# Finishing the last FFN block tile by tile: merged final down-projections, per-tile layer norm and per-tile stores

A Trainium2 kernel in raw Bass, reviewed for correctness before it was run.

## The reference

~~~python
import numpy as np
import jax
import jax.numpy as jnp
def _softmax(x, axis=-1):
    return jax.nn.softmax(x, axis=axis)
def _gelu(x):
    return jax.nn.gelu(x, approximate=True)
def _silu(x):
    return jax.nn.silu(x)
def _sigmoid(x):
    return jax.nn.sigmoid(x)
def _layernorm(x, axis=-1, eps=1e-05):
    m = jnp.mean(x, axis=axis, keepdims=True)
    v = jnp.var(x, axis=axis, keepdims=True)
    return (x - m) / jnp.sqrt(v + eps)
def _scatter_add(tgt, idx, src, axis=0):
    return tgt.at[idx].add(src)
def _segment_sum(src, seg, n):
    return jax.ops.segment_sum(src, seg, n)
kernel_name = 'mk_sandwich_d1_jaxref_r4_d9494c'
def setup_inputs(seed: int=0):
    np.random.seed(seed)
    _w = jnp.asarray
    def _L0_attn_setup():
        import jax, jax.numpy as jnp
        import numpy as np
        B, S, D = (8, 512, 256)
        EPS = 1e-07
        def _loc_weights(steps):
            idx = jnp.arange(steps)
            location = jnp.abs(idx[None, :] - idx[:, None]).astype(jnp.float32)
            lw = 1.0 / (location + EPS) * (location != 0).astype(jnp.float32)
            return lw
        key = jax.random.key(seed)
        kx, kw = jax.random.split(key)
        x = jax.random.normal(kx, (B, S, D), dtype=jnp.float32)
        limit = float(np.sqrt(6.0 / (D + D)))
        W = jax.random.uniform(kw, (D, D), dtype=jnp.float32, minval=-limit, maxval=limit)
        b = jnp.zeros((D,), dtype=jnp.float32)
        return {'x': x, 'W': W, 'b': b}
    _L0_attn_in = _L0_attn_setup()
    def _L0_ffn_setup():
        import jax, jax.numpy as jnp
        import numpy as np
        B, T, H = (8, 512, 256)
        F = 1024
        E = 8
        TOP_K = 2
        key = jax.random.key(seed)
        ks = jax.random.split(key, 6)
        s_h = 1.0 / np.sqrt(H)
        s_f = 1.0 / np.sqrt(F)
        return {'hidden_states': jax.random.normal(ks[0], (B, T, H), dtype=jnp.float32), 'gate_w': jax.random.uniform(ks[1], (H, E), minval=-s_h, maxval=s_h, dtype=jnp.float32), 'w1': jax.random.uniform(ks[2], (E, H, F), minval=-s_h, maxval=s_h, dtype=jnp.float32), 'b1': jax.random.uniform(ks[3], (E, F), minval=-s_h, maxval=s_h, dtype=jnp.float32), 'w2': jax.random.uniform(ks[4], (E, F, H), minval=-s_f, maxval=s_f, dtype=jnp.float32), 'b2': jax.random.uniform(ks[5], (E, H), minval=-s_f, maxval=s_f, dtype=jnp.float32)}
    _L0_ffn_in = _L0_ffn_setup()
    _d = {'L0_attn_x': _L0_attn_in['x'], 'L0_attn_W': _L0_attn_in['W'], 'L0_attn_b': _L0_attn_in['b'], 'L0_ffn_gate_w': _L0_ffn_in['gate_w'], 'L0_ffn_w1': _L0_ffn_in['w1'], 'L0_ffn_b1': _L0_ffn_in['b1'], 'L0_ffn_w2': _L0_ffn_in['w2'], 'L0_ffn_b2': _L0_ffn_in['b2']}
    _x0 = _d['L0_attn_x']
    _d['L0_attn_x'] = jax.random.normal(jax.random.fold_in(jax.random.key(seed), 1), (1, 4096, 256), dtype=_x0.dtype)
    del _x0
    return _d
def reference(L0_attn_x, L0_attn_W, L0_attn_b, L0_ffn_gate_w, L0_ffn_w1, L0_ffn_b1, L0_ffn_w2, L0_ffn_b2):
    def _L0_attn_ref(x, W, b):
        import jax, jax.numpy as jnp
        import numpy as np
        B, S, D = (8, 512, 256)
        EPS = 1e-07
        def _loc_weights(steps):
            idx = jnp.arange(steps)
            location = jnp.abs(idx[None, :] - idx[:, None]).astype(jnp.float32)
            lw = 1.0 / (location + EPS) * (location != 0).astype(jnp.float32)
            return lw
        steps = x.shape[1]
        x_tran = jnp.matmul(x, W) + b
        weights = jnp.einsum('bsd,btd->bst', x_tran, x)
        lw = _loc_weights(steps)
        weights = jnp.exp(jnp.tanh(weights * lw))
        off_diag = 1.0 - jnp.eye(steps, dtype=weights.dtype)
        weights = weights * off_diag
        weights = weights / (jnp.sum(weights, axis=-1, keepdims=True) + EPS)
        return jnp.matmul(weights, x)
    def _L0_ffn_ref(hidden_states, gate_w, w1, b1, w2, b2):
        import jax, jax.numpy as jnp
        import numpy as np
        B, T, H = (8, 512, 256)
        F = 1024
        E = 8
        TOP_K = 2
        b, t, h = hidden_states.shape
        seq_rep = hidden_states.mean(axis=1)
        router_logits = seq_rep @ gate_w
        probs = jax.nn.softmax(router_logits.astype(jnp.float32), axis=-1)
        top_w, top_i = jax.lax.top_k(probs, TOP_K)
        top_w = top_w / top_w.sum(axis=-1, keepdims=True)
        top_w = top_w.astype(hidden_states.dtype)
        combine = jnp.zeros((b, E), dtype=hidden_states.dtype)
        combine = combine.at[jnp.arange(b)[:, None], top_i].set(top_w)
        out = jnp.zeros_like(hidden_states)
        for e in range(E):
            hmid = jax.nn.gelu(jnp.einsum('bth,hf->btf', hidden_states, w1[e]) + b1[e], approximate=False)
            y = jnp.einsum('btf,fh->bth', hmid, w2[e]) + b2[e]
            out = out + combine[:, e][:, None, None] * y
        return out
    x = L0_attn_x
    x = x + _layernorm(_L0_attn_ref(_layernorm(x, axis=-1), L0_attn_W, L0_attn_b), axis=-1)
    x = x + _layernorm(_L0_ffn_ref(_layernorm(x, axis=-1), L0_ffn_gate_w, L0_ffn_w1, L0_ffn_b1, L0_ffn_w2, L0_ffn_b2), axis=-1)
    return x
_drawn_inputs = setup_inputs
def setup_inputs(seed=0):
    import zlib
    import numpy as np
    out = dict(_drawn_inputs(seed))
    spreads = {'L0_attn_b': (0.0, 0.474)}
    factors = {}
    for name, (base, spread) in spreads.items():
        noise = np.random.default_rng([zlib.crc32(name.encode()), seed]).standard_normal(out[name].shape)
        drawn = base * np.exp(spread * noise) if base else spread * noise
        out[name] = jnp.asarray(drawn.astype(out[name].dtype))
    for name, factor in factors.items():
        out[name] = (out[name] * factor).astype(out[name].dtype)
    return out
~~~

## The kernel before

This version passed the check below.

Parts that the change does not touch are left out, as marked.

~~~python
from contextlib import ExitStack
import concourse.bass as bass
from concourse import mybir
ALU = mybir.AluOpType
ACT = mybir.ActivationFunctionType
AX_X = mybir.AxisListType.X
F32 = mybir.dt.float32
F16 = mybir.dt.float16
I32 = mybir.dt.int32
P = 128
EPS_LN = 1e-5
EPS_W = 1e-7
WSCALE = 16.0
TOP = 2
WARM = 64
def program(nc, x_d, W_d, b_d, gate_d, w1_d, b1_d, w2_d, b2_d, out_d):
    _, S, D = x_d.shape
    E, _, F = w1_d.shape
    KD = D // P
    NT = S // P
    IB = 512
    TB = IB // P
    NB = S // IB
    NP = NT // 2
    BLK = KD * IB
    VW = 2 * D + 2
    VLO = D + 2
    LWOFF = S - 1
    LWW = 2 * S - P
    LW0 = LWOFF - (IB - 1)
    LWCUT = (LW0, LW0 + LWW // 4, LWW)
    LC = 2 * S // P
    FT = F // P
    FP = FT // 2
    NQ = TOP * FP
    FC = 2 * P
    LWA = max(LWW, NQ * (KD * FC + 2 * D))
    PF = 3 * NB + 2
    EC = 9 + 2 * TB
    with ExitStack() as ctx:
        def sb(name, shape, dt=F32):
            return ctx.enter_context(nc.sbuf_tensor(name, shape, dt))
        def sem(name):
            return ctx.enter_context(nc.semaphore(name))
# ... lines 45 to 101 left out
        sc = ctx.enter_context(nc.psum_tensor("sc", [P, 2, 2, IB], F32))
        acc = ctx.enter_context(nc.psum_tensor("acc", [P, TB, 512], F32))
# ... lines 104 to 193 left out
        lflat = nc.dram_tensor("lflat", [1, 2 * S], F32, kind="Internal").ap()
        block = ctx.enter_context(nc.Block())
        @block.sync
        def _(sp):
            xv = x_d[0].rearrange("(g t p) d -> g p t d", t=TB, p=P)
            def load_x(g, landed):
                sp.dma_start(xres[:, TB * g:TB * g + TB, :], xv[g]).then_inc(landed, 16)
            def load_lw(part, c0, c1):
                sp.dma_start(lw[:, c0:c1], bass.AP(lflat.tensor, c0, [[1, P], [1, c1 - c0]])).then_inc(lw_in[part], 16)
            load_x(0, x_in[0])
            sp.dma_start(Wf[:, :, :], W_d.rearrange("(k p) n -> p k n", p=P)).then_inc(w_in, 16)
            load_x(1, x_in[1])
            sp.wait_ge(ltoe_ok, 1)
            sp.dma_start(lflat.rearrange("a (p c) -> (a p) c", p=P), ltoe[:, 3, :]).then_inc(lflat_out, 16)
            load_x(2, x_in[2])
            sp.wait_ge(lflat_out, 16)
            load_lw(0, LWCUT[0], LWCUT[1])
            load_x(3, x_in[3])
            for g in range(4, NB):
                load_x(g, xrest_in)
            load_lw(1, LWCUT[1], LWCUT[2])
            load_lw(2, 0, LWCUT[0])
            for e in range(TOP):
                sp.wait_ge(route_ok, e + 1)
                ex = sp.value_load(eidx[0:1, e:e + 1], min_val=0, max_val=E - 1)
                for f in range(FP):
                    q = e * FP + f
                    sp.dma_start(w1f[:, q], w1_d[bass.ds(ex, 1), :, f * FC:(f + 1) * FC]
                                 .rearrange("a (k p) f -> p (a k) f", p=P)).then_inc(w1_in[q], 16)
                    sp.dma_start(w2f[:, q], w2_d[bass.ds(ex, 1), f * FC:(f + 1) * FC, :]
                                 .rearrange("a (s p) d -> p (a s) d", p=P)).then_inc(w2_in[q], 16)
            ov = out_d[0].rearrange("(g t p) d -> g p t d", t=TB, p=P)
            for g in range(NB - 1):
                sp.wait_ge(fin_ok, g + 1)
                sp.dma_start(ov[g], xres[:, TB * g:TB * g + TB, :]).then_inc(store_ok, 16)
            for i, ts in enumerate(halves):
                sp.wait_ge(fin_ok, NB + i)
                sp.dma_start(ov[NB - 1][:, ts, :], xres[:, NT - TB + ts.start:NT - TB + ts.stop, :]).then_inc(store_ok, 16)
            sp.wait_ge(store_ok, 16 * (NB + 1))
        @block.gpsimd
        def _(pool):
            pool.iota(ltoe[:, 0, :], [[1, LC]], base=-LWOFF, channel_multiplier=LC,
                      allow_small_or_imprecise_dtypes=True).then_inc(iota_ok, 1)
            pool.memset(half[:, :], -0.5).then_inc(consts, 1)
            pool.memset(ident[:, :], 0.0).then_inc(consts, 1)
            pool.memset(identf[:, :], 0.0).then_inc(consts, 1)
            pool.wait_ge(consts, 3)
            for m in (ident, identf):
                pool.affine_select(out=m[:, :], in_=m[:, :], compare_op=ALU.not_equal, fill=1.0, base=0,
                                   pattern=[[-1, P]], channel_multiplier=1).then_inc(ident_ok, 1)
            pool.memset(vmat[:, :].rearrange("p (t w) -> p t w", w=VW)[:, :, D:D + 2], 1.0).then_inc(ones_col, 1)
            pool.memset(ones[:, :], 1.0).then_inc(consts, 1)
            pool.memset(tcol[:, :], 1.0 / S).then_inc(consts, 1)
            pool.memset(hsum[:, :], 0.0).then_inc(consts, 1)
            pool.iota(rev[:, :], [[-1, E]], base=E, channel_multiplier=0,
                      allow_small_or_imprecise_dtypes=True).then_inc(consts, 1)
            def power(n, u):
                pool.wait_ge(var_ok, n + 1)
                pool.tensor_tensor(rstd[:, u, :], vtmp[:, u, :], half[:, 0:TB], ALU.pow).then_inc(rstd_ok, 1)
            def ln_x(g, u):
                power(g, u)
                pool.wait_ge(vh_ok, g + 1)
                pool.tensor_tensor(vblock(g, VLO, D), xn_f[:, u], vblock(g, 0, D),
                                   ALU.subtract).then_inc(vl_ok, 1)
            power(0, 0)
            ln_x(1, 1)
            with pool.Fori(1, NB // 2) as m:
                for u in range(2):
                    ln_x(2 * m + u, u)
            pool.wait_ge(vh_ok, NB)
            def rebuild_xn(b):
                pool.wait_ge(vl_ok, NB)
                pool.tensor_tensor(xdiag, vblock(b, 0, D), vblock(b, VLO, D), ALU.add).then_inc(xdiag_ok, 1)
            def finish_x1(b):
                x1 = bass.AP(xres, b * TB * D, [[NT * D, P], [D, TB], [1, D]])
                pool.tensor_tensor(x1, x1, bass.AP(mk, 0, [[TB, P], [1, TB], [0, D]]), ALU.subtract).then_inc(x1_kept, 1)
            def half_power(n, u, ts):
                pool.wait_ge(var_ok, n + 1)
                pool.tensor_tensor(rstd[:, u, ts], vtmp[:, u, ts], half[:, ts], ALU.pow).then_inc(rstd_ok, 1)
            with pool.Fori(0, NB - 1) as b:
                rebuild_xn(b)
                for u in range(2):
                    power(NB + 2 * b + u, u)
                pool.wait_ge(ec, EC * b + 7 + 2 * TB)
                finish_x1(b)
            rebuild_xn(NB - 1)
            for u in range(2):
                for i, ts in enumerate(halves):
                    half_power(3 * NB - 2 + 2 * u + i, u, ts)
            pool.wait_ge(hs_ok, NB)
            finish_x1(NB - 1)
            pool.dma_start(b2all, bass.AP(b2_d.tensor, 0, [[0, P], [D, E], [1, D]])).then_inc(b2_in, 16)
            with pool.Fori(0, NB - 1) as b:
                power(PF + b, 0)
            for i, ts in enumerate(halves):
                half_power(PF + NB - 1 + i, 0, ts)
        @block.tensor
        def _(pe):
            def transposes(g):
                if not isinstance(g, int) or g > 1:
                    pe.wait_ge(z_ok, 2 * g - 1)
                for part, lo in enumerate((0, VLO)):
                    dst = tdst(g, part)
                    pe.wait_ge((vh_ok, vl_ok)[part], g + 1)
                    for k in range(KD):
                        for t in range(TB):
                            mm = pe.transpose(dst[:, k * IB + t * P:k * IB + t * P + P],
                                              vtile(TB * g + t, lo + k * P, P), ident[:, :])
                    mm.then_inc(tp_ok, 1)
            def xt_product(g):
                pe.wait_ge(tp_hi, g + 1)
                pe.wait_ge(tp_lo, g + 1)
                if not isinstance(g, int) or g > 0:
                    pe.wait_ge(z_ok, 2 * g)
                for m in range(KD):
                    for i, (wp, xp) in enumerate(((Wh, xnTh), (Wl, xnTh), (Wh, xnTl))):
                        for k in range(KD):
                            mm = pe.matmul(sc[:, 1, m, :], wp[:, k, m * P:(m + 1) * P], tr(xp, g, k, 0, IB),
                                           start=(i == 0 and k == 0), stop=(i == 2 and k == KD - 1))
                    mm.then_inc(xt_ok, 1)
            def scores(b, h, u, wait_z=True):
                if wait_z:
                    pe.wait_ge(z_ok, b * NP + 2 * h + u - 1)
                for s in range(2):
                    for i, (jm, im) in enumerate(((xnTh, xtTh), (xnTl, xtTh), (xnTh, xtTl))):
                        for k in range(KD):
                            mm = pe.matmul(sc[:, u, s, :], tr(jm, h, k, (2 * u + s) * P, P), tr(im, b, k, 0, IB),
                                           start=(i == 0 and k == 0), stop=(i == 2 and k == KD - 1))
                mm.then_inc(scores_ok, 1)
            def pv(b, jp, u, start=False, stop=False, fresh=False):
                pe.wait_ge(p_ok, b * NP + jp + 1)
                for t in range(TB):
# ... lines 326 to 335 left out
                    if stop and t < TB - 1:
                        mm.then_inc(acc_done, 1)
                mm.then_inc(pv_ok, 1)
            def block0_step(g, first=False):
                if first:
                    pe.wait_ge(z_ok, 1)
# ... lines 342 to 345 left out
                pe.wait_ge(tp_lo, g + 1)
                scores(0, g, 0, wait_z=False)
                xt_product(g)
                pv(0, 2 * g - 2, 0, start=first, fresh=first)
                pe.wait_ge(xtf_ok, KD * (g + 1))
                scores(0, g, 1, wait_z=False)
            def warm_up(n):
                with pe.Fori(0, n // 8):
# ... lines 354 to 363 left out
            pe.wait_ge(xt_lo, KD)
            scores(0, 0, 0, wait_z=False)
            transposes(1)
            scores(0, 0, 1, wait_z=False)
            block0_step(1, first=True)
            with pe.Fori(2, NB) as g:
# ... lines 370 to 373 left out
            for u in range(2):
                scores(1, 0, u)
                pv(0, NP - 2 + u, u, stop=(u == 1))
            def attention(b, last=False):
                for u in range(2):
                    scores(b, 1, u)
# ... lines 380 to 391 left out
            def h_transposes(b):
# ... lines 393 to 396 left out
                for part, src in enumerate((xtTh, xtTl)):
                    dst = sc16[:, b % 2, part, :] if b < NB - 1 else acc16[:, (3, 0)[part], :]
                    for k in range(KD):
                        for t in range(TB):
                            at = b * BLK + t * D + k * P
                            mm = pe.transpose(dst[:, k * IB + t * P:k * IB + t * P + P],
                                              src[:, at:at + P], ident[:, :])
                mm.then_inc(ht_ok, 1)
            pe.wait_ge(z_ok, NB * NP)
            for b in range(NB - 1):
# ... lines 407 to 409 left out
            pe.wait_ge(hs_ok, NB)
            pe.wait_ge(acc_out, NT)
            for k in range(KD):
                mm = pe.matmul(acc[:, 0, k:k + 1], hsum[:, k * P:(k + 1) * P], tcol[:, :], start=True, stop=True)
            mm.then_inc(hmean_ok, 1)
            pe.wait_ge(meanT_ok, KD)
            for k in range(KD):
                mm = pe.matmul(acc[:, 1, 0:E], meanB[:, k, :], gate[:, k, :], start=(k == 0), stop=(k == KD - 1))
            mm.then_inc(logit_ok, 1)
            pe.transpose(acc[:, 2, 0:E * FT], b1rows[:, :], identf[0:E * FT, 0:E * FT]).then_inc(b1t_ok, 1)
            warm_up(WARM)
            h_transposes(NB - 1)
            def up(b, q, u, n, loaded=False, first=False):
                if not first:
                    pe.wait_ge(gelu_ok, 2 * n - 2)
                if not loaded:
                    pe.wait_ge(w1_hi, q + 1)
                    pe.wait_ge(w1_lo, q + 1)
                for s in range(2):
                    for i, (wm, hm) in enumerate(((w1h, xnTh), (w1l, xnTh), (w1h, xnTl))):
                        for k in range(KD):
                            mm = pe.matmul(sc[:, u, s, :], wm[:, q, k, s * P:(s + 1) * P], tr(hm, b, k, 0, IB),
                                           start=(i == 0 and k == 0), stop=(i == 2 and k == KD - 1))
                mm.then_inc(up_ok, 1)
            def down(b, q, u, n, loaded=False, fresh=False, final=False):
                pe.wait_ge(g_ok, n + 1)
                if not loaded:
                    pe.wait_ge(w2_hi, q + 1)
                    pe.wait_ge(w2_lo, q + 1)
                for t in range(TB):
                    if q == 0 and not fresh:
                        pe.wait_ge(y_out, TB * (b - 1) + t + 1)
                    for s in range(2):
                        c = s * IB + t * P
                        pe.matmul(acc[:, t, 0:D], ph[:, u, c:c + P], w2h[:, q, s, :],
                                  start=(q == 0 and s == 0), stop=False)
                        pe.matmul(acc[:, t, 0:D], ph[:, u, c:c + P], w2l[:, q, s, :], start=False, stop=False)
                        mm = pe.matmul(acc[:, t, 0:D], pl[:, u, c:c + P], w2h[:, q, s, :],
                                       start=False, stop=(q == NQ - 1 and s == 1))
                    if final and q == NQ - 1:
                        mm.then_inc(last_down, 1)
                if not (final and q == NQ - 1):
                    mm.then_inc(down_ok, 1)
            def ffn(b, first=False, last=False):
                for q in range(NQ):
                    n = b * NQ + q
                    if q + 2 < NQ:
                        up(b, q + 2, q % 2, n + 2, loaded=not first)
                    elif not last:
                        up(b + 1, q + 2 - NQ, q % 2, n + 2, loaded=True)
                    down(b, q, q % 2, n, loaded=not first, fresh=first, final=last)
            pe.wait_ge(ht_hi, NB - 1)
            pe.wait_ge(ht_lo, NB - 1)
            for q in range(2):
                up(0, q, q, q, first=True)
            pe.wait_ge(ht_hi, NB)
            pe.wait_ge(ht_lo, NB)
            ffn(0, first=True)
            with pe.Fori(1, NB - 1) as b:
                ffn(b)
            ffn(NB - 1, last=True)
        @block.scalar
        def _(act):
            act.dma_start(gate[:, :, :], gate_d.rearrange("(k p) e -> p k e", p=P)).then_inc(small_in, 16)
            act.dma_start(bcol[:, :], b_d.rearrange("(k p) -> p k", p=P), allow_slow_non_contiguous=True).then_inc(small_in, 16)
            act.dma_start(b1rows[:, :], b1_d.rearrange("e (t p) -> (e t) p", p=P)).then_inc(small_in, 16)
            act.wait_ge(w_in, 16)
            act.activation(Wh[:, :, :], Wf[:, :, :], ACT.Copy, scale=WSCALE).then_inc(w_hi, 1)
            def v_hi(g, u):
# ... lines 479 to 485 left out
            def xt_bias(g):
                if not isinstance(g, int) or g > 0:
                    act.wait_ge(xt_lo, KD * g)
                for m in range(KD):
                    act.wait_ge(xt_ok, KD * g + m + 1)
                    act.activation(bass.AP(accs, m * IB + IB - 1, [[TB * (D + 1), P], [-1, IB]]), sc[:, 1, m, :], ACT.Identity,
                                   bias=bcol[:, m:m + 1], scale=1.0 / WSCALE).then_inc(xtf_ok, 1)
            def softexp(n, u, fresh=False):
                act.wait_ge(z_ok, n + 1)
                act.activation(zbuf[:, u], zbuf[:, u], ACT.Tanh).then_inc(tanh_ok, 1)
# ... lines 496 to 500 left out
            def drain(b):
                if not isinstance(b, int) or b > 0:
                    act.wait_ge(epi_ok, b)
                for t in range(TB):
                    if t < TB - 1:
                        act.wait_ge(acc_done, (TB - 1) * b + t + 1)
                    else:
                        act.wait_ge(pv_ok, NP * (b + 1))
                    act.activation(accs[:, t, :], acc[:, t, 0:D + 1], ACT.Copy).then_inc(acc_out, 1)
            copy_xnT(0)
            act.wait_ge(small_in, 48)
            xt_bias(0)
            v_hi(1, 1)
            def block0_step(g, v, first=False, last=False):
                copy_xnT(g)
                if first:
# ... lines 517 to 532 left out
            drain(0)
            def attention(b, last=False):
                with act.Fori(1, NP // 2) as h:
                    for u in range(2):
# ... lines 537 to 550 left out
            act.wait_ge(lmax_ok, 1)
            act.activation(rt[:, 0, :], acc[:, 1, 0:E], ACT.Exp, bias=rc[:, 1:2]).then_inc(lexp_ok, 1)
            act.wait_ge(b1t_ok, 1)
            act.activation(b1cols[:, :], acc[:, 2, 0:E * FT], ACT.Copy).then_inc(b1c_ok, 1)
            act.activation(rc[:, 15:16], tcol[:, :], ACT.Gelu).then_inc(table_ok, 1)
            act.wait_ge(ht_ok, NB)
# ... lines 557 to 560 left out
            def w2_high(q):
                act.wait_ge(w2_sc, q + 1)
                act.activation(w2h[:, q], w2f[:, q], ACT.Copy).then_inc(w2_hi, 1)
            def gelus(q, u, n, fresh=False):
                act.wait_ge(up_ok, n + 1)
                if not fresh:
                    act.wait_ge(g_ok, n - 1)
                for s in range(2):
                    act.activation(ebuf[:, u, s * IB:(s + 1) * IB], sc[:, u, s, :], ACT.Gelu,
                                   bias=b1sel[:, 2 * q + s:2 * q + s + 1], scale=1.0 / WSCALE).then_inc(gelu_ok, 1)
            def ffn(b, last=False):
                for q in range(2, NQ):
                    gelus(q, q % 2, b * NQ + q)
# ... lines 574 to 576 left out
                if last:
                    return
                act.wait_ge(down_ok, NQ * (b + 1))
                act.wait_ge(fin_ok, b)
                for t in range(TB):
# ... lines 582 to 602 left out
        def _(ve):
# ... lines 604 to 672 left out
            def epi_att_var(b):
                ve.wait_ge(ec, EC * b + 4)
                ve.tensor_tensor(vsc[:, :], mv[:, 0, :, 1], rden2[:, :], ALU.mult).then_inc(ec, 1)
                ve.wait_ge(ec, EC * b + 5)
                ve.tensor_scalar(vtmp[:, 0, :], vsc[:, :], EPS_LN, None, ALU.add).then_inc(var_ok, 1)
            def epi_x1(b):
                ve.wait_ge(rstd_ok, NB + 2 * b + 1)
                ve.tensor_tensor(kfac[:, :], rstd[:, 0, :], rden[:, :], ALU.mult).then_inc(ec, 1)
                ve.wait_ge(ec, EC * b + 6)
                for t in range(TB):
                    ve.scalar_tensor_tensor(out=xtile(b)(t), in0=accs[:, t, 0:D], scalar=kfac[:, t:t + 1],
                                            in1=xtile(b)(t), op0=ALU.mult, op1=ALU.add).then_inc(ec, 1)
                if not isinstance(b, int) or b > 0:
                    ve.wait_ge(x1_kept, b)
                ve.tensor_tensor(mk[:, :], mv[:, 0, :, 0], kfac[:, :], ALU.mult).then_inc(ec, 1)
            def epi_x1_stats(b):
                ve.wait_ge(ec, EC * b + 7 + TB)
                norm_stats(xtile(b), NB + 2 * b + 1, 1)
                norm_var(NB + 2 * b + 1, 1)
            def epi_h(b):
                ve.wait_ge(rstd_ok, NB + 2 * b + 2)
                for t in range(TB):
                    ve.tensor_scalar(accs[:, t, 0:D], xtile(b)(t),
                                     mv[:, 1, t, 0:1], rstd[:, 1, t:t + 1], ALU.subtract, ALU.mult).then_inc(ec, 1)
            def epi_h_sum(b):
                ve.wait_ge(ec, EC * b + 7 + 2 * TB)
                ve.tensor_reduce(htot[:, :], accs[:, :, 0:D].rearrange("p t d -> p d t"), AX_X, ALU.add).then_inc(ec, 1)
                ve.wait_ge(ec, EC * b + 8 + 2 * TB)
                ve.tensor_tensor(hsum[:, :], hsum[:, :], htot[:, :], ALU.add).then_inc(hs_ok, 1)
            def epi_h_hi(b):
                hh = bass.AP(xtTh, b * BLK, [[NB * BLK, P], [D, TB], [1, D]])
                ve.tensor_copy(hh, accd).then_inc(ec, 1)
            def epi_h_lo(b):
                ve.wait_ge(ec, EC * (b + 1))
                hh = bass.AP(xtTh, b * BLK, [[NB * BLK, P], [D, TB], [1, D]])
                hl = bass.AP(xtTl, b * BLK, [[NB * BLK, P], [D, TB], [1, D]])
                ve.tensor_tensor(hl, accd, hh, ALU.subtract).then_inc(epi_ok, 1)
            ve.wait_ge(x_in[0], 16)
            x_stats(0, 0)
            ve.wait_ge(w_in, 16)
            ve.wait_ge(w_hi, 1)
            ve.scalar_tensor_tensor(out=Wl[:, :, :], in0=Wf[:, :, :], scalar=WSCALE, in1=Wh[:, :, :],
                                    op0=ALU.mult, op1=ALU.subtract).then_inc(w_lo, 1)
            x_norm(0, 0)
            ve.wait_ge(xn_ok, 1)
            ve.tensor_copy(vblock(0, 0, D), xn_f[:, 0]).then_inc(vh_ok, 1)
            ve.wait_ge(vh_ok, 1)
            ve.tensor_tensor(vblock(0, VLO, D), xn_f[:, 0], vblock(0, 0, D), ALU.subtract).then_inc(vl_ok, 1)
            ve.wait_ge(x_in[1], 16)
            x_stats(1, 1)
# ... lines 723 to 751 left out
            for jp in range(2):
                weigh(1, jp, jp)
                split(NP - 1 + jp, 1 - jp)
            def attention(b, last=False):
                for jp in range(2, 10):
                    weigh(b, jp, jp % 2)
# ... lines 758 to 770 left out
                        epi_h(b - 1)
                    if jp == 8:
                        epi_h_sum(b - 1)
                        epi_h_hi(b - 1)
                    if jp == 9:
                        epi_h_lo(b - 1)
                with ve.Fori(5, NP // 2) as h:
                    for u in range(2):
                        weigh(b, 2 * h + u, u)
                        split(b * NP + 2 * h + u - 1, 1 - u)
                for jp in range(2):
                    if not last:
                        weigh(b + 1, jp, jp)
                    if jp == 0 or not last:
                        split(b * NP + NP + jp - 1, 1 - jp)
            with ve.Fori(1, NB - 1) as b:
                attention(b)
            attention(NB - 1, last=True)
            def half_stats(src, n, u, ts):
                for t in range(ts.start, ts.stop):
                    ve.bn_stats(stats[:, u, t, :], src(t)).then_inc(st_ok, 1)
                ve.wait_ge(st_ok, TB * n + ts.stop)
                for t in range(ts.start, ts.stop):
                    ve.bn_aggr(mv[:, u, t, :], stats[:, u, t, :]).then_inc(mv_ok, 1)
                ve.wait_ge(mv_ok, TB * n + ts.stop)
            steps = [0]
            def did(ins):
                ins.then_inc(lastb, 1)
                steps[0] += 1
                return steps[0]
            b = NB - 1
            x2 = [bass.AP(xres, (b * TB + t) * D, [[NT * D, P], [1, D]]) for t in range(TB)]
            diag = []
            ve.wait_ge(xdiag_ok, NB)
            for ts in halves:
                ve.wait_ge(acc_out, TB * b + ts.stop)
                den_made = did(ve.tensor_scalar(den[:, ts], accs[:, ts, D], -1.0, EPS_W, ALU.add, ALU.add))
                diag.append(did(ve.tensor_tensor(accs[:, ts, 0:D], accs[:, ts, 0:D], xdiag[:, ts], ALU.subtract)))
                ve.wait_ge(lastb, den_made)
                ve.reciprocal(rden[:, ts], den[:, ts]).then_inc(lastb, 1)
                steps[0] += 1
            for i, ts in enumerate(halves):
                ve.wait_ge(lastb, diag[i] + 1)
                squared = did(ve.tensor_tensor(rden2[:, ts], rden[:, ts], rden[:, ts], ALU.mult))
                half_stats(lambda t: accs[:, t, 0:D], 3 * NB - 2, 0, ts)
                ve.wait_ge(lastb, squared)
                scaled = did(ve.tensor_tensor(vsc[:, ts], mv[:, 0, ts, 1], rden2[:, ts], ALU.mult))
                ve.wait_ge(lastb, scaled)
                ve.tensor_scalar(vtmp[:, 0, ts], vsc[:, ts], EPS_LN, None, ALU.add).then_inc(var_ok, 1)
            x1_made = []
            ve.wait_ge(x1_kept, b)
            for i, ts in enumerate(halves):
                ve.wait_ge(rstd_ok, 3 * NB - 2 + i + 1)
                kfac_made = did(ve.tensor_tensor(kfac[:, ts], rstd[:, 0, ts], rden[:, ts], ALU.mult))
                ve.wait_ge(lastb, kfac_made)
                did(ve.tensor_tensor(mk[:, ts], mv[:, 0, ts, 0], kfac[:, ts], ALU.mult))
                for t in range(ts.start, ts.stop):
                    made = did(ve.scalar_tensor_tensor(out=x2[t], in0=accs[:, t, 0:D], scalar=kfac[:, t:t + 1],
                                                       in1=x2[t], op0=ALU.mult, op1=ALU.add))
                x1_made.append(made)
            for i, ts in enumerate(halves):
                ve.wait_ge(lastb, x1_made[i])
                half_stats(lambda t: x2[t], 3 * NB - 1, 1, ts)
                ve.tensor_scalar(vtmp[:, 1, ts], mv[:, 1, ts, 1], EPS_LN, None, ALU.add).then_inc(var_ok, 1)
            for i, ts in enumerate(halves):
                ve.wait_ge(rstd_ok, 3 * NB + i + 1)
                for t in range(ts.start, ts.stop):
                    h_made = did(ve.tensor_scalar(accs[:, t, 0:D], x2[t], mv[:, 1, t, 0:1], rstd[:, 1, t:t + 1],
                                                  ALU.subtract, ALU.mult))
            ve.wait_ge(lastb, h_made)
            summed = did(ve.tensor_reduce(htot[:, :], accs[:, :, 0:D].rearrange("p t d -> p d t"), AX_X, ALU.add))
            ve.wait_ge(lastb, summed)
            ve.tensor_tensor(hsum[:, :], hsum[:, :], htot[:, :], ALU.add).then_inc(hs_ok, 1)
            hh = bass.AP(xtTh, b * BLK, [[NB * BLK, P], [D, TB], [1, D]])
            hl = bass.AP(xtTl, b * BLK, [[NB * BLK, P], [D, TB], [1, D]])
            h_hi = did(ve.tensor_copy(hh, accd))
            links = [0]
            def link(ins):
                links[0] += 1
                ins.then_inc(rchain, 1)
                ve.wait_ge(rchain, links[0])
# ... lines 852 to 855 left out
            for k in range(KD):
                ve.tensor_scalar(meanB[:, k, :], ones[:, :], meanT[:, k:k + 1], None, ALU.mult).then_inc(meanT_ok, 1)
            ve.wait_ge(logit_ok, 1)
            link(ve.tensor_reduce(LMAX, acc[:, 1, 0:E], AX_X, ALU.max))
            ve.tensor_scalar(NLMAX, LMAX, -1.0, None, ALU.mult).then_inc(lmax_ok, 1)
            ve.wait_ge(lexp_ok, 1)
            link(ve.tensor_reduce(ESUM, EXPS, AX_X, ALU.add))
# ... lines 863 to 867 left out
            link(ve.tensor_reduce(R1, CAND1, AX_X, ALU.max))
            ve.tensor_scalar(eidx[:, 0:1], R1, -1.0, float(E), ALU.mult, ALU.add).then_inc(route_ok, 1)
            link(ve.tensor_scalar(ONE1, rev[:, :], R1, None, ALU.is_equal))
            link(ve.scalar_tensor_tensor(out=REST, in0=ONE1, scalar=-2.0, in1=PROBS, op0=ALU.mult, op1=ALU.add))
# ... lines 872 to 874 left out
            link(ve.tensor_reduce(R2, CAND2, AX_X, ALU.max))
            ve.tensor_scalar(eidx[:, 1:2], R2, -1.0, float(E), ALU.mult, ALU.add).then_inc(route_ok, 1)
            ve.wait_ge(lastb, h_hi)
            ve.tensor_tensor(hl, accd, hh, ALU.subtract).then_inc(epi_ok, 1)
            link(ve.tensor_scalar(ONE2, rev[:, :], R2, None, ALU.is_equal))
            link(ve.tensor_tensor(PS, P1, P2, ALU.add))
# ... lines 881 to 886 left out
            for i, one in enumerate((ONE1, ONE2)):
                link(ve.tensor_tensor(bprod[:, i], b1cols[:, :].rearrange("p (e t) -> p t e", e=E),
                                      one.unsqueeze(1).broadcast_to([P, FT, E]), ALU.mult))
                ve.tensor_reduce(b1sel[:, i * FT:(i + 1) * FT], bprod[:, i], AX_X, ALU.add).then_inc(b1sel_ok, 1)
            def w2_scale(q):
                ve.wait_ge(w2_in[q], 16)
                ve.tensor_scalar(w2f[:, q], w2f[:, q], (C1, C2)[q // FP], WSCALE, ALU.mult, ALU.mult).then_inc(w2_sc, 1)
            def w1_split(q):
                ve.wait_ge(w1_hi, q + 1)
                ve.scalar_tensor_tensor(out=w1l[:, q], in0=w1f[:, q], scalar=WSCALE, in1=w1h[:, q],
                                        op0=ALU.mult, op1=ALU.subtract).then_inc(w1_lo, 1)
            def w2_split(q):
                ve.wait_ge(w2_hi, q + 1)
                ve.tensor_tensor(w2l[:, q], w2f[:, q], w2h[:, q], ALU.subtract).then_inc(w2_lo, 1)
            def gsplit(n, u, fresh=False):
                ve.wait_ge(gelu_ok, 2 * n + 2)
                if not fresh:
                    ve.wait_ge(down_ok, n - 1)
                ve.tensor_copy(ph[:, u], ebuf[:, u]).then_inc(ghi_ok, 1)
                ve.wait_ge(ghi_ok, n + 1)
                ve.tensor_tensor(pl[:, u], ebuf[:, u], ph[:, u], ALU.subtract).then_inc(g_ok, 1)
            def fin_bias(b):
                ve.wait_ge(y_out, TB * (b + 1))
                ve.tensor_tensor(accd, accd, b2c[:, :].unsqueeze(1).broadcast_to([P, TB, D]), ALU.add).then_inc(fc, 1)
            def fin_stats(b):
                ve.wait_ge(fc, (TB + 1) * b + 1)
                norm_stats(lambda t: accs[:, t, 0:D], 3 * NB + b, 0)
                norm_var(3 * NB + b, 0)
            def fin_norm(b):
                ve.wait_ge(rstd_ok, PF + b + 1)
                for t in range(TB):
                    ve.tensor_scalar(accs[:, t, 0:D], accs[:, t, 0:D], mv[:, 0, t, 0:1], rstd[:, 0, t:t + 1],
                                     ALU.subtract, ALU.mult).then_inc(fc, 1)
            def fin_add(b):
                ve.wait_ge(fc, (TB + 1) * (b + 1))
                x2 = bass.AP(xres, b * TB * D, [[NT * D, P], [D, TB], [1, D]])
                ve.tensor_tensor(x2, x2, accd, ALU.add).then_inc(fin_ok, 1)
            ve.wait_ge(ht_ok, NB)
            ve.tensor_copy(xnTl[:, (NB - 1) * BLK:NB * BLK], acc16[:, 0, :]).then_inc(ht_lo, 1)
# ... lines 926 to 941 left out
                        link(ve.scalar_tensor_tensor(out=b2c[:, :], in0=b2all[:, e, :], scalar=comb[:, e:e + 1],
                                                     in1=b2c[:, :], op0=ALU.mult, op1=ALU.add))
            def ffn(b):
                for q in range(NQ):
                    gsplit(b * NQ + q, q % 2)
                    if q == 2:
                        fin_bias(b - 1)
                    if q == 3:
                        fin_stats(b - 1)
                    if q == 4:
                        fin_norm(b - 1)
                    if q == 5:
                        fin_add(b - 1)
            ve.wait_ge(x1_kept, NB)
            with ve.Fori(1, NB) as b:
                ffn(b)
            last = 4 * NB - 1
            ve.wait_ge(fin_ok, NB - 1)
            for t in range(TB):
                ve.wait_ge(last_down, t + 1)
                ve.scalar_tensor_tensor(out=accs[:, t, 0:D], in0=acc[:, t, 0:D], scalar=1.0 / WSCALE, in1=b2c[:, :],
                                        op0=ALU.mult, op1=ALU.add).then_inc(tail, 1)
            for i, ts in enumerate(halves):
                ve.wait_ge(tail, ts.stop)
                half_stats(lambda t: accs[:, t, 0:D], last, 0, ts)
                ve.tensor_scalar(vtmp[:, 0, ts], mv[:, 0, ts, 1], EPS_LN, None, ALU.add).then_inc(var_ok, 1)
            for i, ts in enumerate(halves):
                ve.wait_ge(rstd_ok, PF + NB + i)
                for t in range(ts.start, ts.stop):
                    ve.tensor_scalar(accs[:, t, 0:D], accs[:, t, 0:D], mv[:, 0, t, 0:1], rstd[:, 0, t:t + 1],
                                     ALU.subtract, ALU.mult).then_inc(tail, 1)
                ve.wait_ge(tail, TB + ts.stop)
                x2 = xres[:, NT - TB + ts.start:NT - TB + ts.stop, :]
                ve.tensor_tensor(x2, x2, accs[:, ts, 0:D], ALU.add).then_inc(fin_ok, 1)
_INS = ['L0_attn_x', 'L0_attn_W', 'L0_attn_b', 'L0_ffn_gate_w', 'L0_ffn_w1', 'L0_ffn_b1', 'L0_ffn_w2', 'L0_ffn_b2']
_OUTS = [((1, 4096, 256), 'float32')]
def kernel(**inputs):
    import numpy as _np
    import concourse.bacc as _bacc
    from concourse import mybir as _mybir
    from concourse.bass_utils import run_bass_kernel_spmd as _run
    nc = _bacc.Bacc("TRN2", target_bir_lowering=False, num_devices=1)
    arrays, args = {}, []
    for name in _INS:
        a = _np.ascontiguousarray(inputs[name])
        arrays[f"in_{name}_dram"] = a
        args.append(nc.dram_tensor(f"in_{name}_dram", a.shape, _mybir.dt.from_np(a.dtype), kind="ExternalInput").ap())
    for i, (shape, dtype) in enumerate(_OUTS):
        dt = _mybir.dt.from_np(_np.dtype(dtype))
        args.append(nc.dram_tensor(f"out_{i}_dram", shape, dt, kind="ExternalOutput").ap())
    program(nc, *args)
    r = _run(nc, [arrays], core_ids=[0])
    return r.results[0]["out_0_dram"]
~~~

## The change

The tail of the last block worked in two halves of two tiles each. The change makes it a pipeline over single tiles. The tensor engine merges the last two down-projection chunks into `last_downs`, so tile t is complete before tile t+1 begins. The vector engine then evacuates a tile, takes its statistics, and normalises the tile before it while the pool engine computes the reciprocal square root. Each finished tile is stored at once, which shortens the serial end of the kernel.

~~~diff
--- before.py
+++ after.py
@@ -225,12 +225,12 @@
             ov = out_d[0].rearrange("(g t p) d -> g p t d", t=TB, p=P)
             for g in range(NB - 1):
                 sp.wait_ge(fin_ok, g + 1)
                 sp.dma_start(ov[g], xres[:, TB * g:TB * g + TB, :]).then_inc(store_ok, 16)
-            for i, ts in enumerate(halves):
-                sp.wait_ge(fin_ok, NB + i)
-                sp.dma_start(ov[NB - 1][:, ts, :], xres[:, NT - TB + ts.start:NT - TB + ts.stop, :]).then_inc(store_ok, 16)
-            sp.wait_ge(store_ok, 16 * (NB + 1))
+            for t in range(TB):
+                sp.wait_ge(fin_ok, NB + t)
+                sp.dma_start(ov[NB - 1][:, t, :], xres[:, NT - TB + t, :]).then_inc(store_ok, 16)
+            sp.wait_ge(store_ok, 16 * (NB - 1 + TB))
         @block.gpsimd
         def _(pool):
             pool.iota(ltoe[:, 0, :], [[1, LC]], base=-LWOFF, channel_multiplier=LC,
                       allow_small_or_imprecise_dtypes=True).then_inc(iota_ok, 1)
@@ -266,9 +266,9 @@
                 pool.tensor_tensor(xdiag, vblock(b, 0, D), vblock(b, VLO, D), ALU.add).then_inc(xdiag_ok, 1)
             def finish_x1(b):
                 x1 = bass.AP(xres, b * TB * D, [[NT * D, P], [D, TB], [1, D]])
                 pool.tensor_tensor(x1, x1, bass.AP(mk, 0, [[TB, P], [1, TB], [0, D]]), ALU.subtract).then_inc(x1_kept, 1)
-            def half_power(n, u, ts):
+            def part_power(n, u, ts):
                 pool.wait_ge(var_ok, n + 1)
                 pool.tensor_tensor(rstd[:, u, ts], vtmp[:, u, ts], half[:, ts], ALU.pow).then_inc(rstd_ok, 1)
             with pool.Fori(0, NB - 1) as b:
                 rebuild_xn(b)
@@ -278,16 +278,16 @@
                 finish_x1(b)
             rebuild_xn(NB - 1)
             for u in range(2):
                 for i, ts in enumerate(halves):
-                    half_power(3 * NB - 2 + 2 * u + i, u, ts)
+                    part_power(3 * NB - 2 + 2 * u + i, u, ts)
             pool.wait_ge(hs_ok, NB)
             finish_x1(NB - 1)
             pool.dma_start(b2all, bass.AP(b2_d.tensor, 0, [[0, P], [D, E], [1, D]])).then_inc(b2_in, 16)
             with pool.Fori(0, NB - 1) as b:
                 power(PF + b, 0)
-            for i, ts in enumerate(halves):
-                half_power(PF + NB - 1 + i, 0, ts)
+            for t in range(TB):
+                part_power(PF + NB - 1 + t, 0, slice(t, t + 1))
         @block.tensor
         def _(pe):
             def transposes(g):
                 if not isinstance(g, int) or g > 1:
@@ -430,9 +430,9 @@
                         for k in range(KD):
                             mm = pe.matmul(sc[:, u, s, :], wm[:, q, k, s * P:(s + 1) * P], tr(hm, b, k, 0, IB),
                                            start=(i == 0 and k == 0), stop=(i == 2 and k == KD - 1))
                 mm.then_inc(up_ok, 1)
-            def down(b, q, u, n, loaded=False, fresh=False, final=False):
+            def down(b, q, u, n, loaded=False, fresh=False):
                 pe.wait_ge(g_ok, n + 1)
                 if not loaded:
                     pe.wait_ge(w2_hi, q + 1)
                     pe.wait_ge(w2_lo, q + 1)
@@ -445,20 +445,32 @@
                                   start=(q == 0 and s == 0), stop=False)
                         pe.matmul(acc[:, t, 0:D], ph[:, u, c:c + P], w2l[:, q, s, :], start=False, stop=False)
                         mm = pe.matmul(acc[:, t, 0:D], pl[:, u, c:c + P], w2h[:, q, s, :],
                                        start=False, stop=(q == NQ - 1 and s == 1))
-                    if final and q == NQ - 1:
-                        mm.then_inc(last_down, 1)
-                if not (final and q == NQ - 1):
-                    mm.then_inc(down_ok, 1)
+                mm.then_inc(down_ok, 1)
+            def last_downs(b, n):
+                pe.wait_ge(g_ok, n + 2)
+                for t in range(TB):
+                    for u in range(2):
+                        for s in range(2):
+                            c = s * IB + t * P
+                            pe.matmul(acc[:, t, 0:D], ph[:, u, c:c + P], w2h[:, NQ - 2 + u, s, :], start=False, stop=False)
+                            pe.matmul(acc[:, t, 0:D], ph[:, u, c:c + P], w2l[:, NQ - 2 + u, s, :], start=False, stop=False)
+                            mm = pe.matmul(acc[:, t, 0:D], pl[:, u, c:c + P], w2h[:, NQ - 2 + u, s, :],
+                                           start=False, stop=(u == 1 and s == 1))
+                    mm.then_inc(last_down, 1)
             def ffn(b, first=False, last=False):
                 for q in range(NQ):
                     n = b * NQ + q
                     if q + 2 < NQ:
                         up(b, q + 2, q % 2, n + 2, loaded=not first)
                     elif not last:
                         up(b + 1, q + 2 - NQ, q % 2, n + 2, loaded=True)
-                    down(b, q, q % 2, n, loaded=not first, fresh=first, final=last)
+                    if last and q >= NQ - 2:
+                        continue
+                    down(b, q, q % 2, n, loaded=not first, fresh=first)
+                if last:
+                    last_downs(b, b * NQ + NQ - 2)
             pe.wait_ge(ht_hi, NB - 1)
             pe.wait_ge(ht_lo, NB - 1)
             for q in range(2):
                 up(0, q, q, q, first=True)
@@ -785,9 +797,9 @@
                         split(b * NP + NP + jp - 1, 1 - jp)
             with ve.Fori(1, NB - 1) as b:
                 attention(b)
             attention(NB - 1, last=True)
-            def half_stats(src, n, u, ts):
+            def part_stats(src, n, u, ts):
                 for t in range(ts.start, ts.stop):
                     ve.bn_stats(stats[:, u, t, :], src(t)).then_inc(st_ok, 1)
                 ve.wait_ge(st_ok, TB * n + ts.stop)
                 for t in range(ts.start, ts.stop):
@@ -811,9 +823,9 @@
                 steps[0] += 1
             for i, ts in enumerate(halves):
                 ve.wait_ge(lastb, diag[i] + 1)
                 squared = did(ve.tensor_tensor(rden2[:, ts], rden[:, ts], rden[:, ts], ALU.mult))
-                half_stats(lambda t: accs[:, t, 0:D], 3 * NB - 2, 0, ts)
+                part_stats(lambda t: accs[:, t, 0:D], 3 * NB - 2, 0, ts)
                 ve.wait_ge(lastb, squared)
                 scaled = did(ve.tensor_tensor(vsc[:, ts], mv[:, 0, ts, 1], rden2[:, ts], ALU.mult))
                 ve.wait_ge(lastb, scaled)
                 ve.tensor_scalar(vtmp[:, 0, ts], vsc[:, ts], EPS_LN, None, ALU.add).then_inc(var_ok, 1)
@@ -829,9 +841,9 @@
                                                        in1=x2[t], op0=ALU.mult, op1=ALU.add))
                 x1_made.append(made)
             for i, ts in enumerate(halves):
                 ve.wait_ge(lastb, x1_made[i])
-                half_stats(lambda t: x2[t], 3 * NB - 1, 1, ts)
+                part_stats(lambda t: x2[t], 3 * NB - 1, 1, ts)
                 ve.tensor_scalar(vtmp[:, 1, ts], mv[:, 1, ts, 1], EPS_LN, None, ALU.add).then_inc(var_ok, 1)
             for i, ts in enumerate(halves):
                 ve.wait_ge(rstd_ok, 3 * NB + i + 1)
                 for t in range(ts.start, ts.stop):
@@ -956,24 +968,25 @@
             with ve.Fori(1, NB) as b:
                 ffn(b)
             last = 4 * NB - 1
             ve.wait_ge(fin_ok, NB - 1)
+            def tail_norm(t):
+                ve.wait_ge(rstd_ok, PF + NB + t)
+                ve.tensor_scalar(accs[:, t, 0:D], accs[:, t, 0:D], mv[:, 0, t, 0:1], rstd[:, 0, t:t + 1],
+                                 ALU.subtract, ALU.mult).then_inc(tail, 1)
+                ve.wait_ge(tail, 2 * t + 3 if t < TB - 1 else 2 * TB)
+                x2 = xres[:, NT - TB + t, :]
+                ve.tensor_tensor(x2, x2, accs[:, t, 0:D], ALU.add).then_inc(fin_ok, 1)
             for t in range(TB):
                 ve.wait_ge(last_down, t + 1)
                 ve.scalar_tensor_tensor(out=accs[:, t, 0:D], in0=acc[:, t, 0:D], scalar=1.0 / WSCALE, in1=b2c[:, :],
                                         op0=ALU.mult, op1=ALU.add).then_inc(tail, 1)
-            for i, ts in enumerate(halves):
-                ve.wait_ge(tail, ts.stop)
-                half_stats(lambda t: accs[:, t, 0:D], last, 0, ts)
-                ve.tensor_scalar(vtmp[:, 0, ts], mv[:, 0, ts, 1], EPS_LN, None, ALU.add).then_inc(var_ok, 1)
-            for i, ts in enumerate(halves):
-                ve.wait_ge(rstd_ok, PF + NB + i)
-                for t in range(ts.start, ts.stop):
-                    ve.tensor_scalar(accs[:, t, 0:D], accs[:, t, 0:D], mv[:, 0, t, 0:1], rstd[:, 0, t:t + 1],
-                                     ALU.subtract, ALU.mult).then_inc(tail, 1)
-                ve.wait_ge(tail, TB + ts.stop)
-                x2 = xres[:, NT - TB + ts.start:NT - TB + ts.stop, :]
-                ve.tensor_tensor(x2, x2, accs[:, ts, 0:D], ALU.add).then_inc(fin_ok, 1)
+                ve.wait_ge(tail, max(2 * t, 1) + (t > 0))
+                part_stats(lambda t: accs[:, t, 0:D], last, 0, slice(t, t + 1))
+                ve.tensor_scalar(vtmp[:, 0, t:t + 1], mv[:, 0, t, 1:2], EPS_LN, None, ALU.add).then_inc(var_ok, 1)
+                if t > 0:
+                    tail_norm(t - 1)
+            tail_norm(TB - 1)
 _INS = ['L0_attn_x', 'L0_attn_W', 'L0_attn_b', 'L0_ffn_gate_w', 'L0_ffn_w1', 'L0_ffn_b1', 'L0_ffn_w2', 'L0_ffn_b2']
 _OUTS = [((1, 4096, 256), 'float32')]
 def kernel(**inputs):
     import numpy as _np
~~~

## The check

The check is the build for the chip, then a run in the instruction-level simulator with its race detector on. The run must end, and the outputs must be finite and agree with the reference within bounds. The ways it can end:

A. it passes
B. a data race: two accesses to the same memory (SBUF, PSUM or DRAM) that nothing orders, a PSUM bank conflict among them
C. a semaphore race: a wait that different increments can meet, or an increment or clear that is not ordered with a wait and can change what the wait sees
D. deadlock or hang: instructions wait on each other for ever, whether the build finds the cycle, the simulator stops, or the run times out
E. NaN or inf turns up in an output or on the way
F. wrong values: finite, but they differ from the reference by more than the check allows
G. a read of memory that was never written or still holds another tile's data, or an access out of bounds
H. the build refuses the kernel: no space, an operand or instruction that the hardware rules do not allow, or a check of the builder such as low-precision accumulation
I. the chip stops the program with an error

## The review, before the run

The sizes are NB = 8, TB = 4, NT = 32, NQ = 8 and PF = 26.

**Tensor engine: safe.**
- For the last block, `down` runs for q = 0..5, so `down_ok` ends at 62. The largest remaining wait is in `gsplit(63)`, `ve.wait_ge(down_ok, n - 1)`, which is 62. The scalar engine's wait on `NQ * (b + 1)` is skipped by `if last: return`.
- `last_downs(7, 62)` waits for `g_ok` 64, and there are 64 `gsplit` calls. Those need `up` 62 and 63, which are issued at q = 4 and q = 5, before the wait. There is no cycle here.
- `ph[:, u]` with `w2h[:, NQ - 2 + u, s]` pairs u = 0 with q = 6 and u = 1 with q = 7, as `q % 2` did.
- Each `acc[:, t]` is a whole 2 KiB bank. Its group was started at q = 0 after the `y_out` wait, and `start=False` continues it.
- `last_down` rises after the twelfth matmul of tile t. The vector engine therefore reads bank t while the tensor engine writes bank t+1, which is no bank conflict.

**Pool and sync counts: safe.**
- `var_ok` and `rstd_ok` stand at PF + 7 = 33 before the tail. `part_power(33 + t)` waits for `var_ok` 34 + t, and `tail_norm(t)` waits for `rstd_ok` PF + NB + t = 34 + t. These match.
- `st_ok` and `mv_ok` stand at 124, and the waits are `TB * 31 + t + 1`, so they match.
- `fin_ok` stands at 7, and the store of tile t waits for 8 + t. The final `store_ok` is 16 · 11, for seven block stores and four tile stores.
- The slices `vtmp[:, 0, t:t + 1]` and `mv[:, 0, t, 1:2]` are both [P, 1]. The store shapes are both [P, D]. Tile stores touch different columns of `xres` from the tiles still being added.
- Reuse of `accs`, `vtmp` and `rstd` after block 6 is covered by `ve.wait_ge(fin_ok, NB - 1)` and the waits inside `fin_norm` and `fin_add`.

**Vector engine, semaphore `tail`: the doubtful place.** In the code shown, only the evacuation and the normalisation increment it, both on this one in-order queue. The old waits (`ts.stop`, `TB + ts.stop`) also fit a count that starts at zero. In program order:

| Step | `tail` after it | Next wait on `tail` |
|---|---|---|
| evacuate 0 | 1 | `max(0,1)+0` = 1, met |
| evacuate 1 | 2 | `max(2,1)+1` = 3 |
| normalise 0 (in `tail_norm(0)`) | 3 | 3 |
| evacuate 2 | 4 | 5 |
| normalise 1 | 5 | 5 |
| evacuate 3 | 6 | 7 |
| normalise 2 | 7 | 7 |
| normalise 3 | 8 | 8 |

The waits inside `tail_norm` (3, 5, 7, 8) fit this order. The wait before the statistics, `ve.wait_ge(tail, max(2 * t, 1) + (t > 0))`, does not.

At t = 1 it asks for 3 when only two increments have been issued. The third comes from `tail_norm(t - 1)`, which stands after this wait in the same queue, behind `part_stats` and the `var_ok` increment. No other engine raises `tail`, so the vector engine waits for its own later instruction. The count that can be met is `max(2 * t, 1)`, giving 1, 2, 4 and 6.

The stall then spreads. `var_ok` stops at 34, so the pool engine stops waiting for 35. `fin_ok` stays at 7, so the sync engine never passes `sp.wait_ge(fin_ok, NB + t)` at t = 0. The tensor engine has already issued everything and finishes.

Up to that point the changed code shows no unordered access, no uninitialised read and no operand rule broken. Numerics are unchanged, because each bank accumulates its terms in the same order as before.

The least trusted line is `ve.wait_ge(tail, max(2 * t, 1) + (t > 0))`.

A 2%, B 1%, C 1%, D 94%, E 0%, F 1%, G 0%, H 1%, I 0%.

Forecast: D

## The result

The version deadlocked.

~~~text
DeadlockException: Deadlock detected!
simulate(): machine quiescent with 20 timeline(s) still parked — deadlock:
  core 0 I-174: parked on SemWait { wait: SyncWait { sync_type: semaphore, id: 193, ant_name: Some("fin_ok"), wait_mode: sem_ge_imm, wait_value: Some(8), wait_reg: None }, receive_overhead_ns: 0 }
  core 0 I-328: parked on SemWait { wait: SyncWait { sync_type: semaphore, id: 127, ant_name: Some("var_ok"), wait_mode: sem_ge_imm, wait_value: Some(35), wait_reg: None }, receive_overhead_ns: 35 }
  core 0 I-330: parked on DeviceAcquire { device: Engine { engine: Pool, component: WAIT_STAGE }, role: OTHER, parts: DeviceParts { mask: 65535, mode: 0 } }
  core 0 I-332: parked on DeviceAcquire { device: Engine { engine: Pool, component: WAIT_STAGE }, role: OTHER, parts: DeviceParts { mask: 65535, mode: 0 } }
  core 0 I-4944: parked on SemWait { wait: SyncWait { sync_type: semaphore, id: 191, ant_name: Some("tail"), wait_mode: sem_ge_imm, wait_value: Some(3), wait_reg: None }, receive_overhead_ns: 7 }
  core 0 I-4946: parked on DeviceAcquire { device: Engine { engine: DVE, component: WAIT_STAGE }, role: OTHER, parts: DeviceParts { mask: 65535, mode: 0 } }
  core 0 I-4948: parked on DeviceAcquire { device: Engine { engine: DVE, component: WAIT_STAGE }, role: OTHER, parts: DeviceParts { mask: 65535, mode: 0 } }
  core 0 I-4950: parked on DeviceAcquire { device: Engine { engine: DVE, component: WAIT_STAGE }, role: OTHER, parts: DeviceParts { mask: 65535, mode: 0 } }
  core 0 I-4952: parked on DeviceAcquire { device: Engine { engine: DVE, component: WAIT_STAGE }, role: OTHER, parts: DeviceParts { mask: 65535, mode: 0 } }
  core 0 I-4954: parked on DeviceAcquire { device: Engine { engine: DVE, component: WAIT_STAGE }, role: OTHER, parts: DeviceParts { mask: 65535, mode: 0 } }
  core 0 I-4956: parked on DeviceAcquire { device: Engine { engine: DVE, component: WAIT_STAGE }, role: OTHER, parts: DeviceParts { mask: 65535, mode: 0 } }
  core 0 I-4958: parked on DeviceAcquire { device: Engine { engine: DVE, component: WAIT_STAGE }, role: OTHER, parts: DeviceParts { mask: 65535, mode: 0 } }
  core 0 I-4960: parked on DeviceAcquire { device: Engine { engine: DVE, component: WAIT_STAGE }, role: OTHER, parts: DeviceParts { mask: 65535, mode: 0 } }
  core 0 I-4968: parked on DeviceAcquire { device: Engine { engine: DVE, component: ISSUE_QUEUE }, role: OTHER, parts: DeviceParts { mask: 65535, mode: 0 } }
  core 0 I-4982: parked on DeviceAcquire { device: Engine { engine: Pool, component: WAIT_STAGE 
~~~

## The repair

A later version passed the same check. Against the failing version:

~~~diff
--- before.py
+++ after.py
@@ -974,19 +974,19 @@
                 ve.tensor_scalar(accs[:, t, 0:D], accs[:, t, 0:D], mv[:, 0, t, 0:1], rstd[:, 0, t:t + 1],
                                  ALU.subtract, ALU.mult).then_inc(tail, 1)
                 ve.wait_ge(tail, 2 * t + 3 if t < TB - 1 else 2 * TB)
                 x2 = xres[:, NT - TB + t, :]
                 ve.tensor_tensor(x2, x2, accs[:, t, 0:D], ALU.add).then_inc(fin_ok, 1)
             for t in range(TB):
                 ve.wait_ge(last_down, t + 1)
                 ve.scalar_tensor_tensor(out=accs[:, t, 0:D], in0=acc[:, t, 0:D], scalar=1.0 / WSCALE, in1=b2c[:, :],
                                         op0=ALU.mult, op1=ALU.add).then_inc(tail, 1)
-                ve.wait_ge(tail, max(2 * t, 1) + (t > 0))
+                ve.wait_ge(tail, max(2 * t, 1))
                 part_stats(lambda t: accs[:, t, 0:D], last, 0, slice(t, t + 1))
                 ve.tensor_scalar(vtmp[:, 0, t:t + 1], mv[:, 0, t, 1:2], EPS_LN, None, ALU.add).then_inc(var_ok, 1)
                 if t > 0:
                     tail_norm(t - 1)
             tail_norm(TB - 1)
 _INS = ['L0_attn_x', 'L0_attn_W', 'L0_attn_b', 'L0_ffn_gate_w', 'L0_ffn_w1', 'L0_ffn_b1', 'L0_ffn_w2', 'L0_ffn_b2']
 _OUTS = [((1, 4096, 256), 'float32')]
 def kernel(**inputs):
     import numpy as _np
~~~

## Why

The fault is the wait before the statistics in the new tail loop:

`ve.wait_ge(tail, max(2 * t, 1) + (t > 0))`

Two lines shown raise `tail`: the evacuation (`scalar_tensor_tensor` into `accs[:, t, 0:D]`) and the `tensor_scalar` in `tail_norm`. Both are vector engine instructions. From a start of zero, code order on that engine is:

1. t = 0: evacuate tile 0, so `tail` becomes 1. The wait asks for 1 and is met. Statistics follow, and `var_ok` goes from 33 to 34.
2. t = 1: evacuate tile 1, so `tail` becomes 2. The wait asks for max(2, 1) + 1 = 3.
3. Only after that wait, in the same trip, come `part_stats`, the `var_ok` increment to 35, and `tail_norm(t - 1)`, whose `tensor_scalar` would make the third increment.

The waiter stands ahead of its holder in one engine's instruction stream, so the vector engine waits for an instruction of its own that it cannot reach.

The tool message fits. I-4944 is parked on `tail` with `wait_value: Some(3)`. Two places in the code shown ask for 3: this wait at t = 1, and `2 * t + 3` in `tail_norm(0)`. The second stands after trip 1's `var_ok` increment. The pool engine is still parked on `var_ok` at 35 (I-328), which is `part_power(PF + NB - 1 + 1, ...)`, so that increment never happened. The stuck wait is therefore the first of the two.

The sync engine's park on `fin_ok` at 8 (I-174) is the store wait `NB + t` at t = 0. The increment it needs follows `tail_norm(0)`'s normalisation. The printed DVE and Pool entries that hold `WAIT_STAGE` or `ISSUE_QUEUE` requests fit instructions queued behind the two stuck waits.

The formula was also one too high at the next two trips: 5 where only 4 would have been issued at t = 2, and 7 where only 6 would have been at t = 3. Removing the offset at t = 1 alone would have moved the stall, not ended it (not run).

The repair changes only this line, to `max(2 * t, 1)`, which gives 1, 2, 4 and 6. At each trip that is exactly the number of increments issued before the wait: t + 1 evacuations, plus t − 1 normalisations when t > 0. Because it equals the whole count so far, meeting it means that the evacuation of tile t has completed before `bn_stats` reads it. This is a cure: the ordering that the wait exists for is kept at full strength, and the later version passed the same check, race detector included.

The waits inside `tail_norm` (3, 5, 7, 8) were already right and are untouched. `last_downs`, `part_power`, the per-tile stores and the `store_ok` total are also unchanged in the repair and had no part in the fault.

The message does not print the value `tail` had reached, it does not map I-4944 to a source line, and its list is cut off. The value 2 comes from counting the code shown.

## On a chip

It would very likely hang a chip too, because the wait can be met only by a later instruction of the same in-order queue; no chip run is shown. The Trainium skill, page "Debugging Trainium Hangs", names an unsatisfiable set of semaphore waits among the causes of kernel hangs.

## The review in hindsight

The review was right in both letter and cause. The step that decided it was the table that lists each `tail` increment in program order beside the next wait. It shows 2 against 3 at t = 1, with the third increment in `tail_norm(t - 1)` later in the same queue.

Its account of the spread to the pool and sync engines fits the message as well; the cut-off list does not show whether the tensor engine finished. It had `var_ok` stopping at 34 with the pool engine waiting for 35, and the sync engine stuck at `sp.wait_ge(fin_ok, NB + t)` for t = 0; the tool printed 35 and 8. It also gave the formula that the repair uses, `max(2 * t, 1)`. No real flaw stands out.

## What to carry to other kernels

When a loop is turned into a software pipeline, with step t followed by the finish of step t − 1, recount every shared semaphore in the new program order and write the running total beside each wait. A wait that asks for more than has been issued ahead of it, when only its own engine raises the semaphore, can never be met. For a wait on increments that come from the waiting engine alone, counted from zero, the total issued so far is both the largest value that can be met and the value at which all of them have landed. Check the first trip on which the pattern changes, and then the later trips with the same formula.
